# A change to a kernel

A Trainium2 kernel in raw Bass. Each change is traced through the code before it is run; then its result is given, and at the end why.

## The reference

~~~python
import numpy as np
import jax
import jax.numpy as jnp
def _softmax(x, axis=-1):
    return jax.nn.softmax(x, axis=axis)
def _gelu(x):
    return jax.nn.gelu(x, approximate=True)
def _silu(x):
    return jax.nn.silu(x)
def _sigmoid(x):
    return jax.nn.sigmoid(x)
def _layernorm(x, axis=-1, eps=1e-05):
    m = jnp.mean(x, axis=axis, keepdims=True)
    v = jnp.var(x, axis=axis, keepdims=True)
    return (x - m) / jnp.sqrt(v + eps)
def _scatter_add(tgt, idx, src, axis=0):
    return tgt.at[idx].add(src)
def _segment_sum(src, seg, n):
    return jax.ops.segment_sum(src, seg, n)
kernel_name = 'mk_adj_preln_d1_adj_r2_42ec4a'
def setup_inputs(seed: int=0):
    np.random.seed(seed)
    _w = jnp.asarray
    def _rec_inputs():
        import jax
        import jax.numpy as jnp
        _gk = jax.random.key(seed)
        x = -0.001003 + 1 * jax.random.normal(jax.random.fold_in(_gk, 1), (6144, 128), jnp.float32)
        _a = jax.random.bernoulli(jax.random.fold_in(_gk, 2), 0.000651042, (6144, 6144))
        adj = _a.astype(jnp.int32)
        return (x, adj)
    x, adj = _rec_inputs()
    def _L0_gnn_setup():
        import jax, jax.numpy as jnp
        import numpy as np
        M = 6144
        N = 6144
        D = 128
        TEMPERATURE = 0.07
        NEG_PAD = jnp.float32(-2 ** 32 + 1)
        key = jax.random.key(seed)
        k1, k2, k3, k4 = jax.random.split(key, 4)
        xx_anchor = jax.random.normal(k1, (M, D), dtype=jnp.float32)
        inp = jax.random.normal(k2, (N, D), dtype=jnp.float32)
        adj = (jax.random.uniform(k3, (M, N)) < 0.002).astype(jnp.int32)
        limit = jnp.sqrt(6.0 / (D + D)).astype(jnp.float32)
        weight = jax.random.uniform(k4, (D, D), minval=-limit, maxval=limit, dtype=jnp.float32)
        return {'xx_anchor': xx_anchor, 'input': inp, 'adj': adj, 'weight': weight}
    _L0_gnn_all = _L0_gnn_setup()
    _L0_gnn_in = {k: v for k, v in _L0_gnn_all.items() if k in ('input', 'weight')}
    del _L0_gnn_all
    return {'x': x, 'adj': adj, 'L0_gnn_input': _L0_gnn_in['input'], 'L0_gnn_weight': _L0_gnn_in['weight']}
def reference(x, adj, L0_gnn_input, L0_gnn_weight):
    import jax
    import jax.numpy as jnp
    def _L0_gnn_ref(xx_anchor, input, adj, weight):
        import jax, jax.numpy as jnp
        import numpy as np
        M = 6144
        N = 6144
        D = 128
        TEMPERATURE = 0.07
        NEG_PAD = jnp.float32(-2 ** 32 + 1)
        anchor_adj = jnp.einsum('md,de,ne->mn', xx_anchor, weight, input)
        scores = jnp.where(adj > 0, anchor_adj, NEG_PAD)
        atten = jax.nn.softmax(scores / TEMPERATURE, axis=1)
        return atten @ input
    h = jnp.maximum(_layernorm(x, axis=-1), 0.0)
    x = x + _L0_gnn_ref(h, L0_gnn_input, adj, L0_gnn_weight)
    return x
_drawn_inputs = setup_inputs
def setup_inputs(seed=0):
    import zlib
    import numpy as np
    out = dict(_drawn_inputs(seed))
    spreads = {}
    factors = {}
    for name, (base, spread) in spreads.items():
        noise = np.random.default_rng([zlib.crc32(name.encode()), seed]).standard_normal(out[name].shape)
        drawn = base * np.exp(spread * noise) if base else spread * noise
        out[name] = jnp.asarray(drawn.astype(out[name].dtype))
    for name, factor in factors.items():
        out[name] = (out[name] * factor).astype(out[name].dtype)
    return out
~~~

## The kernel

This version passes the check below. Parts that the changes do not touch are left out, as marked.

~~~python
import concourse.bass as bass
from concourse import mybir
from contextlib import ExitStack
def gnn_masked_attention_kernel(
    nc: bass.Bass,
    x: bass.AP,
    adj: bass.AP,
    nodes: bass.AP,
    weight: bass.AP,
    out: bass.AP,
):
    fp32 = mybir.dt.float32
    bf16 = mybir.dt.bfloat16
    fp16 = mybir.dt.float16
# ... lines 15 to 18 left out
    M, D = x.shape
    N = nodes.shape[0]
    P = 128
    TILES = M // P
    BLOCKS = N // P
    TURN = 512
    TURNS = N // TURN
    PER_TURN = TURN // P
    SCORE = 1024
    SCORES = N // SCORE
    CONV = 2048
    CONVS = N // CONV
    PER_CONV = CONV // SCORE
    PER_EXP = SCORE // TURN
    PARTS = 4
    PART = BLOCKS // PARTS
    PART_TURNS = TURNS // PARTS
    EXPONENT = 0xFF << 23
    NODES_TOP = 14
    LEAST_FIELD = 16
    EPS = 1e-5
    H_SCALE = 2.0 ** 12
    Y_TOP = 14
    LEAST_Y_FIELD = 101
# ... lines 43 to 55 stand in the diff
    x_v = x.rearrange("(t p) d -> t p d", p=P)
    out_v = out.rearrange("(t p) d -> t p d", p=P)
    nodes_v = nodes.rearrange("(b p) d -> p b d", p=P)
    ctx = ExitStack()
    with ctx:
        def sb(name, shape, dt):
            return ctx.enter_context(nc.sbuf_tensor(name, shape, dt))
        def pb(name, shape, dt):
            return ctx.enter_context(nc.psum_tensor(name, shape, dt))
        def sem(name):
            return ctx.enter_context(nc.semaphore(name))
        yT_hi = sb("yT_hi", [P, N], fp16)
        yT_lo = sb("yT_lo", [P, N], fp16)
        v = sb("v", [P, BLOCKS, 2, D], fp16)
        nodes_raw = sb("nodes_raw", [P, BLOCKS, D], fp32)
        probs = sb("probs", [P, 2, N], fp32)
        adj_i = sb("adj_i", [P, CONVS, CONV], int32)
# ... lines 73 to 78 stand in the diff
        x_ln = sb("x_ln", [P, 2, D], fp32)
        x_res = sb("x_res", [P, 2, D], fp32)
        fin_a = sb("fin_a", [P, 2, D], fp32)
        fin = sb("fin", [P, 2, D], fp32)
        ident = sb("ident", [P, P], fp32)
        w = sb("w", [P, D], fp32)
        wT = sb("wT", [P, D], fp32)
        minus_half = sb("minus_half", [P, 1], fp32)
        stats = sb("stats", [P, 2, 6], fp32)
        mean_var = sb("mean_var", [P, 2, 2], fp32)
        var_eps = sb("var_eps", [P, 2, 1], fp32)
        rstd = sb("rstd", [P, 2, 1], fp32)
# ... lines 91 to 97 stand in the diff
        part_max = sb("part_max", [P, PARTS], fp32)
        nodes_max = sb("nodes_max", [P, 1], fp32)
        nodes_top = sb("nodes_top", [P, 1], fp32)
        field = sb("field", [P, 1], int32)
        down = sb("down", [P, 1], int32)
        scale_bits = sb("scale_bits", [P, 1], int32)
        unscale_bits = sb("unscale_bits", [P, 1], int32)
        scale = scale_bits[:, :].bitcast(fp32)
        unscale = unscale_bits[:, :].bitcast(fp32)
        w_sum = sb("w_sum", [P, 1], fp32)
        w_top = sb("w_top", [P, 1], fp32)
# ... lines 109 to 111 left out
        y_scale_bits = sb("y_scale_bits", [P, 1], int32)
        y_unscale_bits = sb("y_unscale_bits", [P, 1], int32)
        y_scale = y_scale_bits[:, :].bitcast(fp32)
        y_unscale = y_unscale_bits[:, :].bitcast(fp32)
        exp_scale = sb("exp_scale", [P, 1], fp32)
        spread_w = sb("spread_w", [P, P], fp32)
        spread_nodes = sb("spread_nodes", [P, P], fp32)
        nodesT = probs[:, 1, :]
        ps_s = [pb(f"ps_s{i}", [P, SCORE], fp32) for i in range(2)]
        ps_t = [pb(f"ps_t{i}", [P, TURN], fp32) for i in range(BANKS)]
        ps_o = pb("ps_o", [P, 512], fp32)
        nodes_bank = ps_t[0:2]
        y_bank = [ps_t[2], ps_o]
        top_areas = [ps_s[i][:, TURN:TURN + P] for i in range(2)]
        w_in = sem("w_in")
        nodes_in = [sem(f"nodes_in{i}") for i in range(PARTS)]
        x_ln_in = [sem(f"x_ln_in{i}") for i in range(2)]
        x_res_in = [sem(f"x_res_in{i}") for i in range(2)]
        adj_in = [sem(f"adj_in{i}") for i in range(CONVS)]
        stored = [sem(f"stored{i}") for i in range(2)]
        ident_zero = sem("ident_zero")
        ident_done = sem("ident_done")
        half_done = sem("half_done")
        present_done = sem("present_done")
        absent_done = sem("absent_done")
        stats_done = sem("stats_done")
        aggr_done = sem("aggr_done")
        var_done = sem("var_done")
# ... lines 140 to 143 left out
        hT_lo_done = sem("hT_lo_done")
        turned = sem("turned")
# ... lines 146 to 158 left out
        y_bound_done = sem("y_bound_done")
        y_steps = sem("y_steps")
        scale_steps = sem("scale_steps")
        turn_freed = sem("turn_freed")
        y_made = sem("y_made")
        y_hi_done = sem("y_hi_done")
        y_lo_done = sem("y_lo_done")
        v_hi_done = sem("v_hi_done")
        v_lo_done = sem("v_lo_done")
        scores_made = sem("scores_made")
        masked = sem("masked")
# ... lines 170 to 176 stand in the diff
        inv_done = sem("inv_done")
        fin_a_done = sem("fin_a_done")
        fin_done = sem("fin_done")
        pool_waited = sem("pool_waited")
# ... lines 181 to 186 stand in the diff
            for t in range(HEAD):
                step(t, t % 2, t)
            with eng.Fori(HEAD, TILES - TAIL, 2) as i:
                step(i, 1, None)
                step(i + 1, 0, None)
            for t in range(TILES - TAIL, TILES):
                step(t, t % 2, t)
        block = ctx.enter_context(nc.Block())
        @block.sync
        def _(sp):
            def load_x(u, s):
                sp.dma_start(x_ln[:, s, :], x_v[u]).then_inc(x_ln_in[s], 16)
            def load_adj(u, c):
                sp.dma_start(adj_i[:, c, :], adj_v[u][:, c * CONV:(c + 1) * CONV]).then_inc(adj_in[c], 16)
            sp.dma_start(w[:, :], weight).then_inc(w_in, 16)
            for u in range(2):
                load_x(u, u)
            for i in range(PARTS):
                blocks = slice(i * PART, (i + 1) * PART)
                sp.dma_start(nodes_raw[:, blocks, :], nodes_v[:, blocks, :]).then_inc(nodes_in[i], 16)
            for c in range(CONVS):
                load_adj(0, c)
            sp.dma_start(x_res[:, 0, :], x_v[0]).then_inc(x_res_in[0], 16)
            for u in range(2, 4):
                sp.wait_ge(h_done, u - 1)
                load_x(u, u % 2)
            sp.wait_ge(absent_done, 1)
            load_adj(1, 0)
# ... lines 215 to 228 stand in the diff
                    s = 1 - par
                    sp.dma_start(x_res[:, s, :], x_v[t + 1]).then_inc(x_res_in[s], 16)
            steps(sp, step)
        @block.gpsimd
        def _(pool):
            nc.gpsimd.memset(ident[:, :], 0.0).then_inc(ident_zero, 1)
            nc.gpsimd.memset(minus_half[:, :], -0.5).then_inc(half_done, 1)
            pool.wait_ge(ident_zero, 1)
            nc.gpsimd.affine_select(out=ident[:, :], in_=ident[:, :], compare_op=ALU.not_equal, fill=1.0,
                                    base=0, pattern=[[-1, P]], channel_multiplier=1).then_inc(ident_done, 1)
            pool.wait_ge(half_done, 1)
            def make_h(u, s, free):
                pool.wait_ge(aggr_done, u + 1)
                pool.sem_inc(pool_waited, 1)
                nc.gpsimd.tensor_scalar(var_eps[:, s, :], mean_var[:, s, 1:2], EPS, H_SCALE ** -2, ALU.add, ALU.mult)\
                    .then_inc(var_done, 1)
                pool.wait_ge(var_done, u + 1)
                nc.gpsimd.tensor_tensor(rstd[:, s, :], var_eps[:, s, :], minus_half[:, :], ALU.pow)\
                    .then_inc(rstd_done, 1)
                pool.wait_ge(rstd_done, u + 1)
                if free:
                    pool.wait_ge(h_turned, u - 1)
                pool.sem_inc(pool_waited, 1)
                nc.gpsimd.tensor_scalar(h[:, s, :], x_ln[:, s, :], mean_var[:, s, 0:1], rstd[:, s, :],
                                        ALU.subtract, ALU.mult).then_inc(h_done, 1)
            def convert(u, c, free):
                pool.wait_ge(adj_in[c], u * 16 + 16)
                if free:
                    pool.wait_ge(masked, u * SCORES + (PER_CONV * (c + 1) - SCORES))
                pool.sem_inc(pool_waited, 1)
                nc.gpsimd.tensor_scalar(absent[:, c, :], adj_i[:, c, :], 1.0, 0.0, ALU.min, ALU.max)\
                    .then_inc(present_done, 1)
                pool.wait_ge(present_done, u * CONVS + c)
                pool.sem_inc(pool_waited, 1)
                nc.gpsimd.tensor_scalar(absent[:, c, :], absent[:, c, :], -ABSENT, ABSENT, ALU.mult, ALU.add)\
                    .then_inc(absent_done, 1)
            make_h(0, 0, False)
            make_h(1, 1, False)
            pool.wait_ge(absent_done, 1)
            convert(0, 1, False)
            convert(0, 2, False)
# ... lines 270 to 283 stand in the diff
            def hi_h(u, s):
                act.wait_ge(h_turned, u + 1)
                if not (isinstance(u, int) and u < 2):
# ... lines 287 to 309 stand in the diff
                    .then_inc(nodesT_done, 1)
                if k == PART_TURNS:
                    for u in range(2):
                        hi_h(u, u)
            act.wait_ge(y_steps, 3)
            for k in range(TURNS):
# ... lines 316 to 344 stand in the diff
            act.dma_start(out_v[TILES - 1], fin[:, last, :]).then_inc(stored[last], 16)
            for s in range(2):
                act.wait_ge(stored[s], 16 * (TILES // 2))
        @block.vector
        def _(dve):
            def x_stats(u, s):
                dve.wait_ge(x_ln_in[s], loads(u, s))
                nc.vector.bn_stats(stats[:, s, :], x_ln[:, s, :]).then_inc(stats_done, 1)
                dve.wait_ge(stats_done, u + 1)
                dve.sem_inc(dve_waited, 1)
                nc.vector.bn_aggr(mean_var[:, s, :], stats[:, s, :]).then_inc(aggr_done, 1)
            def lo_h(u, s, area):
                dve.wait_ge(hT_hi_done, u + 1)
                nc.vector.scalar_tensor_tensor(out=hT_lo[:, s, :], in0=area[:, 0:P], scalar=0.0,
                                               in1=hT_hi[:, s, :], op0=ALU.max, op1=ALU.subtract)\
                    .then_inc(hT_lo_done, 1)
            def mask(u, s, j):
                dve.wait_ge(absent_done, u * CONVS + (j // PER_CONV + 1))
                dve.wait_ge(scores_made, u * SCORES + (j + 1))
                dve.sem_inc(dve_waited, 1)
                c, part = j // PER_CONV, j % PER_CONV
                nc.vector.tensor_tensor_reduce(
                    out=probs[:, s, j * SCORE:(j + 1) * SCORE],
                    in0=ps_s[j % 2][:, :], in1=absent[:, c, part * SCORE:(part + 1) * SCORE],
                    scale=1.0, scalar=LOWEST, op0=ALU.subtract, op1=ALU.max,
                    accum_out=chunk_max[:, s, j:j + 1]).then_inc(masked, 1)
            def find_max(u, s):
                dve.wait_ge(masked, u * SCORES + SCORES)
                nc.vector.tensor_reduce(row_max[:, s, :], chunk_max[:, s, :], AX.X, ALU.max).then_inc(max_done, 1)
# ... lines 374 to 385 stand in the diff
                dve.wait_ge(recip_done, u + 1)
                nc.vector.tensor_scalar(inv_sum[:, s, :], recip[:, s, :], unscale, None, ALU.mult)\
                    .then_inc(inv_done, 1)
            def finish(u, s, free):
                dve.wait_ge(inv_done, u + 1)
                dve.wait_ge(x_res_in[s], loads(u, s))
                dve.wait_ge(pv_done, u * TURNS + TURNS)
                nc.vector.scalar_tensor_tensor(out=fin_a[:, s, :], in0=ps_o[:, 0:D], scalar=inv_sum[:, s, :],
                                               in1=x_res[:, s, :], op0=ALU.mult, op1=ALU.add)\
                    .then_inc(fin_a_done, 1)
                dve.wait_ge(fin_a_done, u + 1)
                if free:
                    dve.wait_ge(stored[s], loads(u - 2, s))
                nc.vector.scalar_tensor_tensor(out=fin[:, s, :], in0=ps_o[:, D:2 * D], scalar=inv_sum[:, s, :],
                                               in1=fin_a[:, s, :], op0=ALU.mult, op1=ALU.add)\
                    .then_inc(fin_done, 1)
            def y_lo(k):
                dve.wait_ge(y_hi_done, k + 1)
                cols = slice(k * TURN, (k + 1) * TURN)
                nc.vector.scalar_tensor_tensor(out=yT_lo[:, cols], in0=y_bank[k % 2][:, :], scalar=y_scale,
                                               in1=yT_hi[:, cols], op0=ALU.mult, op1=ALU.subtract)\
                    .then_inc(y_lo_done, 1)
            def v_lo(i):
                dve.wait_ge(v_hi_done, i + 1)
                dve.wait_ge(scale_steps, 4)
                blocks = slice(i * PART, (i + 1) * PART)
                nc.vector.scalar_tensor_tensor(out=v[:, blocks, 1, :], in0=nodes_raw[:, blocks, :], scalar=scale,
                                               in1=v[:, blocks, 0, :], op0=ALU.mult, op1=ALU.subtract)\
                    .then_inc(v_lo_done, 1)
            def y_scales():
# ... lines 416 to 423 left out
                nc.vector.tensor_scalar(y_down[:, :], y_field[:, :], float(LEAST_Y_FIELD << 23),
                                        float((2 * 127 + Y_TOP) << 23), ALU.max, ALU.subtract).then_inc(y_steps, 1)
                dve.wait_ge(y_steps, 2)
                nc.vector.tensor_scalar(y_scale_bits[:, :], y_down[:, :], -1.0, None, ALU.mult).then_inc(y_steps, 1)
                nc.vector.tensor_scalar(y_unscale_bits[:, :], y_field[:, :], float(LEAST_Y_FIELD << 23),
                                        float(Y_TOP << 23), ALU.max, ALU.subtract).then_inc(y_steps, 1)
                dve.wait_ge(y_steps, 4)
                nc.vector.tensor_scalar(exp_scale[:, :], y_unscale, 1.0 / (H_SCALE * TEMPERATURE), None, ALU.mult)\
                    .then_inc(y_steps, 1)
            def nodes_scale():
# ... lines 434 to 436 left out
                nc.vector.tensor_scalar(down[:, :], field[:, :], float(LEAST_FIELD << 23),
                                        float((2 * 127 + NODES_TOP) << 23), ALU.max, ALU.subtract)\
                    .then_inc(scale_steps, 1)
                nc.vector.tensor_scalar(unscale_bits[:, :], field[:, :], float(LEAST_FIELD << 23),
                                        float(NODES_TOP << 23), ALU.max, ALU.subtract).then_inc(scale_steps, 1)
# ... lines 442 to 453 left out
            nc.vector.tensor_scalar(spread_w[:, :], ident[:, :], 0.0, w_sum[:, :], ALU.mult, ALU.add)\
                .then_inc(w_spread, 1)
            dve.wait_ge(w_turned, 1)
            nc.vector.tensor_copy(wT[:, :], ps_o[:, 0:D]).then_inc(wT_done, 1)
            x_stats(0, 0)
            x_stats(1, 1)
            dve.wait_ge(w_sums_turned, 1)
            nc.vector.tensor_reduce(w_top[:, :], top_areas[0], AX.X, ALU.max).then_inc(w_top_done, 1)
            for i in range(PARTS):
                find_part_max(i)
                if i == 1:
                    for u in range(2):
                        lo_h(u, u, ps_s[u])
# ... lines 467 to 469 left out
            nc.vector.tensor_scalar(spread_nodes[:, :], ident[:, :], 0.0, nodes_max[:, :], ALU.mult, ALU.add)\
# ... lines 471 to 474 left out
            for k in range(TURNS):
                y_lo(k)
                if k == 1:
                    dve.wait_ge(adj_in[0], 16)
                    nc.vector.tensor_scalar(absent[:, 0, :], adj_i[:, 0, :], 0.0, ABSENT, ALU.is_le, ALU.mult)\
                        .then_inc(absent_done, 1)
                if k == 3:
                    nodes_scale()
                if k == 7:
                    x_stats(2, 0)
                if k >= 4 and k % 2 == 0:
                    mask(0, 0, k // 2 - 2)
            mask(0, 0, SCORES - 2)
# ... lines 488 to 519 stand in the diff
        def _(pe):
            def turn_h(u, s, area):
                pe.wait_ge(h_done, u + 1)
                nc.tensor.transpose(area[:, 0:P], h[:, s, :], ident[:, :]).then_inc(h_turned, 1)
            def score(s, j, i):
                part, y, q = ((hT_hi, yT_hi, 0), (hT_hi, yT_lo, 0), (hT_hi, yT_hi, 1), (hT_hi, yT_lo, 1),
                              (hT_lo, yT_hi, 0), (hT_lo, yT_hi, 1))[i]
                cols = slice(j * SCORE + q * 512, j * SCORE + (q + 1) * 512)
                made = nc.tensor.matmul(ps_s[j % 2][:, q * 512:(q + 1) * 512], part[:, s, :], y[:, cols],
                                        start=(part is hT_hi and y is yT_hi), stop=(part is hT_lo))
                if i == 5:
                    made.then_inc(scores_made, 1)
# ... lines 532 to 559 stand in the diff
            pe.wait_ge(w_spread, 1)
            nc.tensor.transpose(top_areas[0], spread_w[:, :], ident[:, :]).then_inc(w_sums_turned, 1)
            for k in range(TURNS):
                if k % PART_TURNS == 0:
                    pe.wait_ge(nodes_in[k // PART_TURNS], 16)
                if k >= 2:
                    pe.wait_ge(nodesT_done, k - 1)
                for b in range(PER_TURN):
                    made = nc.tensor.transpose(nodes_bank[k % 2][:, b * P:(b + 1) * P],
                                               nodes_raw[:, k * PER_TURN + b, :], ident[:, :])
                made.then_inc(nodes_turned, 1)
                if k == 2:
                    for u in range(2):
                        turn_h(u, u, ps_s[u])
            pe.wait_ge(nodes_spread, 1)
            nc.tensor.transpose(top_areas[1], spread_nodes[:, :], ident[:, :]).then_inc(nodes_tops_turned, 1)
            pe.wait_ge(wT_done, 1)
            for k in range(TURNS + 2):
                if k < TURNS:
                    pe.wait_ge(nodesT_done, k + 1)
                    if k >= 2:
                        pe.wait_ge(y_lo_done, k - 1)
                    nc.tensor.matmul(y_bank[k % 2][:, :], wT[:, :], nodesT[:, k * TURN:(k + 1) * TURN],
                                     start=True, stop=True).then_inc(y_made, 1)
                if k >= 3 and k % 2 == 1:
                    j = (k - 3) // 2
                    if j < 2:
                        pe.wait_ge(hT_lo_done, j + 1)
                    pe.wait_ge(y_lo_done, 2 * (j + 1))
# ... lines 589 to 634 stand in the diff
    import numpy as _np
    import concourse.bacc as _bacc
    from concourse import mybir as _mybir
    from concourse.bass_utils import run_bass_kernel_spmd as _run
    nc = _bacc.Bacc("TRN2", target_bir_lowering=False, num_devices=1)
    arrays, args = {}, []
    for name in _INS:
        a = _np.ascontiguousarray(inputs[name])
        arrays[f"in_{name}_dram"] = a
        args.append(nc.dram_tensor(f"in_{name}_dram", a.shape, _mybir.dt.from_np(a.dtype), kind="ExternalInput").ap())
# ... lines 645 to 649 left out
~~~

## The check

Each version is built for the chip and then run in the instruction-level simulator with its race detector on. The run must end, and the outputs must be finite and agree with the reference within bounds. A version can fail by a data race, a semaphore race, a deadlock, NaN or inf, wrong values, a read of memory that it has not written, or a refusal by the build. The simulator fills memory that was never written with NaN and refuses most reads of bytes that still belong to an earlier tile. The race detector takes semaphore waits and drains, with what follows from them, as order. Queue order serves between TensorE's matmuls and transposes, except in the row-tile case below; on another engine it does not order a compute instruction's write after an earlier compute instruction's read, whatever the distance. It also counts as data races, when nothing orders them, two engines on one PSUM bank and 32-partition quadrant, reads included; two matmuls from different row tiles of one tiling mode into one bank and quadrant; and two Pool instructions in which different Q7 cores both read or both write the same 16 partitions, the cores being counted from each operand's start partition. A wait on an engine's compute instruction covers its earlier compute instructions. Most reads of SBUF or PSUM bytes last written under another tensor's name are refused, padding included.

## Change 1, to the kernel above

~~~diff
--- before.py
+++ after.py
@@ -43,13 +43,18 @@
     ABSENT = 2.0 ** 64
     TEMPERATURE = 0.07
     LOWEST = -3.0e38
-    AHEAD = 2
     BANKS = 3
-    S_AT = {0: (1, 2), 2: (1, 3), 4: (1, 4), 6: (1, 5), 8: (2, 0), 10: (2, 1)}
-    E_AT = {1: (0, 3), 3: (0, 4), 5: (0, 5), 8: (1, 0), 9: (1, 1), 11: (1, 2)}
-    H_AT = 2
-    STATS_AT = 4
-    SUM_AT = 9
+    CYCLES = 3
+    CYCLE = 4
+    P_TURN = {0: 0, 1: 1, 4: 2, 5: 3, 8: 4, 9: 5}
+    MULTIPLIED = (2, 3, 6, 7, 10, 11)
+    S_AT = {2: (1, 4), 3: (1, 5), 6: (2, 0), 7: (2, 1), 10: (2, 2), 11: (2, 3)}
+    P_AT = ((0, 3), (0, 5), (1, 1))
+    D_AT = ((0, 4), (1, 0), (1, 2))
+    D_HALVES = 6
+    P_TURNS = 6
+    SUMS = 9
+    EARLY = 4
     HEAD = 3
     TAIL = 5
     adj_v = adj.rearrange("(t p) n -> t p n", p=P)
@@ -73,6 +78,8 @@
         absent = sb("absent", [P, CONVS, CONV], bf16)
         pT_hi = sb("pT_hi", [P, BANKS, TURN], fp16)
         pT_lo = sb("pT_lo", [P, BANKS, TURN], fp16)
+        split = sb("split", [P, BANKS, 2, TURN], fp16)
+        pT_dma = sb("pT_dma", [P, D_HALVES, 2 * PER_TURN, P], fp16)
         hT_hi = sb("hT_hi", [P, 2, P], fp16)
         hT_lo = sb("hT_lo", [P, 2, P], fp16)
         h = sb("h", [P, 2, D], fp32)
@@ -91,7 +98,7 @@
         chunk_max = sb("chunk_max", [P, 2, SCORES], fp32)
         row_max = sb("row_max", [P, 2, 1], fp32)
         neg_max = sb("neg_max", [P, 2, 1], fp32)
-        chunk_sum = sb("chunk_sum", [P, 2, SCORES], fp32)
+        chunk_sum = sb("chunk_sum", [P, 2, SUMS], fp32)
         row_sum = sb("row_sum", [P, 2, 1], fp32)
         recip = sb("recip", [P, 2, 1], fp32)
         inv_sum = sb("inv_sum", [P, 2, 1], fp32)
@@ -170,7 +177,10 @@
         max_done = sem("max_done")
         neg_max_done = sem("neg_max_done")
         exp_done = sem("exp_done")
-        pT_hi_done = sem("pT_hi_done")
+        exp_d_done = sem("exp_d_done")
+        turned_in = [sem(f"turned_in{i}") for i in range(D_HALVES)]
+        sp_waited = sem("sp_waited")
+        hi_done = sem("hi_done")
         pv_done = sem("pv_done")
         sum_done = sem("sum_done")
         recip_done = sem("recip_done")
@@ -181,6 +191,10 @@
         dve_waited = sem("dve_waited")
         def loads(u, s):
             return u * 8 + (16 - 8 * s)
+        def evac(t, n, at=None):
+            if at == TILES - 1 and n >= 8:
+                n -= 2
+            return t * TURNS + (n + 1 + EARLY)
         def has(at, ahead):
             return at is None or at + ahead < TILES
         def steps(eng, step):
@@ -215,14 +229,35 @@
             for n in range(1, 2 * CONVS):
                 sp.wait_ge(present_done, n)
                 load_adj(n // CONVS + 1, n % CONVS)
+            def turn_d(u, c, g, count):
+                d = c + g
+                sp.wait_ge(turn_freed, count)
+                sp.sem_inc(sp_waited, 1)
+                if not (isinstance(u, int) and u == 0):
+                    sp.wait_ge(pv_done, u * TURNS + (2 * c + g + 1 - TURNS))
+                sp.sem_inc(sp_waited, 1)
+                sp.dma_start_transpose(pT_dma[:, d, :, :], split[:, d % BANKS, :, :].rearrange("p s n -> p (s n)"))\
+                    .then_inc(turned_in[d], 16)
+            for g in range(2):
+                turn_d(0, 0, g, g + 1)
             def step(t, par, at):
-                if has(at, 3):
-                    for c in range(CONVS):
+                def next_adj(c):
+                    if has(at, 3):
                         sp.wait_ge(present_done, t * CONVS + (2 * CONVS + c))
                         load_adj(t + 3, c)
+                for g in range(2):
+                    turn_d(t, 2, g, evac(t, g - 2))
+                next_adj(0)
+                for g in range(2):
+                    turn_d(t, 4, g, evac(t, 2 + g))
+                next_adj(1)
                 if has(at, 4):
                     sp.wait_ge(h_done, t + 3)
                     load_x(t + 4, par)
+                if has(at, 1):
+                    for g in range(2):
+                        turn_d(t + 1, 0, g, evac(t, 6 + g))
+                next_adj(2)
                 if has(at, 1):
                     if at != 0:
                         sp.wait_ge(fin_done, t)
@@ -270,14 +305,14 @@
             make_h(2, 0, True)
             for c in range(CONVS):
                 convert(1, c, True)
+            convert(2, 0, True)
             def step(t, par, at):
-                if has(at, 2):
-                    convert(t + 2, 0, True)
-                if has(at, 3):
-                    make_h(t + 3, 1 - par, True)
                 if has(at, 2):
                     convert(t + 2, 1, True)
                     convert(t + 2, 2, True)
+                if has(at, 3):
+                    make_h(t + 3, 1 - par, True)
+                    convert(t + 3, 0, True)
             steps(pool, step)
         @block.scalar
         def _(act):
@@ -287,23 +322,43 @@
                     act.wait_ge(scores_made, u * SCORES - SCORES)
                 nc.scalar.activation(hT_hi[:, s, :], ps_s[s if isinstance(u, int) and u < 2 else 0][:, 0:P],
                                      ACT.Relu).then_inc(hT_hi_done, 1)
-            def exp(u, s, c):
+            def exp_p(u, s, c):
                 act.wait_ge(neg_max_done, u + 1)
                 part = probs[:, s, c * SCORE:(c + 1) * SCORE]
                 nc.scalar.activation(part, part, ACT.Exp, bias=neg_max[:, s, :], scale=exp_scale[:, :],
-                                     accum_out=chunk_sum[:, s, c:c + 1]).then_inc(exp_done, 1)
+                                     accum_out=chunk_sum[:, s, c // 2:c // 2 + 1]).then_inc(exp_done, 1)
+            def exp_d(u, s, c, g, n, free):
+                d = c + g
+                col = (2 * c + g) * TURN
+                act.wait_ge(neg_max_done, u + 1)
+                if free is not None:
+                    act.wait_ge(turn_freed, free)
+                nc.scalar.activation(ps_t[n % BANKS][:, :], probs[:, s, col:col + TURN], ACT.Exp,
+                                     bias=neg_max[:, s, :], scale=exp_scale[:, :],
+                                     accum_out=chunk_sum[:, s, 3 + d:4 + d]).then_inc(exp_d_done, 1)
+            def hi_d(u, c, g, n):
+                d = c + g
+                act.wait_ge(exp_d_done, u * D_HALVES + (d + 1))
+                if d >= BANKS:
+                    act.wait_ge(turned_in[d - BANKS], u * 16 + 16)
+                elif not (isinstance(u, int) and u == 0):
+                    act.wait_ge(turned_in[d + BANKS], u * 16)
+                nc.scalar.activation(split[:, d % BANKS, 0, :], ps_t[n % BANKS][:, :], ACT.Copy)\
+                    .then_inc(hi_done, 1)
             def v_hi(i):
                 if i == 0:
                     act.wait_ge(scale_steps, 4)
                 blocks = slice(i * PART, (i + 1) * PART)
                 nc.scalar.activation(v[:, blocks, 0, :], nodes_raw[:, blocks, :], ACT.Copy, scale=scale)\
                     .then_inc(v_hi_done, 1)
-            def hi(u, k, early):
-                act.wait_ge(turned, u * TURNS + (k + 1))
-                if not early:
-                    act.wait_ge(pv_done, u * TURNS + (k + 1 - BANKS))
-                nc.scalar.activation(pT_hi[:, k % BANKS, :], ps_t[k % BANKS][:, :], ACT.Copy)\
-                    .then_inc(pT_hi_done, 1)
+            def hi_p(t, k, at):
+                p = P_TURN[k]
+                act.wait_ge(turned, t * P_TURNS + (p + 1))
+                if p >= BANKS:
+                    act.wait_ge(pv_done, t * TURNS + (MULTIPLIED[p - BANKS] + 1))
+                elif at != 0:
+                    act.wait_ge(pv_done, t * TURNS + (MULTIPLIED[p + BANKS] + 1 - TURNS))
+                nc.scalar.activation(pT_hi[:, p % BANKS, :], ps_t[k % BANKS][:, :], ACT.Copy).then_inc(hi_done, 1)
             for k in range(TURNS):
                 act.wait_ge(nodes_turned, k + 1)
                 nc.scalar.activation(nodesT[:, k * TURN:(k + 1) * TURN], nodes_bank[k % 2][:, :], ACT.Copy)\
@@ -316,29 +371,42 @@
                 act.wait_ge(y_made, k + 1)
                 nc.scalar.activation(yT_hi[:, k * TURN:(k + 1) * TURN], y_bank[k % 2][:, :], ACT.Copy, scale=y_scale)\
                     .then_inc(y_hi_done, 1)
-            for c in range(2):
-                exp(0, 0, c)
             for i in range(2):
                 v_hi(i)
-            exp(0, 0, 2)
-            for k in range(AHEAD):
-                hi(0, k, True)
+            for g in range(2):
+                exp_d(0, 0, 0, g, g - 4, None)
+            for g in range(2):
+                hi_d(0, 0, g, g - 4)
+            exp_p(0, 0, 1)
+            for g in range(2):
+                exp_d(0, 0, 2, g, g - 2, 1 if g else None)
+            for g in range(2):
+                hi_d(0, 2, g, g - 2)
             def step(t, par, at):
-                for k in range(TURNS):
-                    if k == H_AT + 1 and has(at, 2):
+                nxt = 1 - par
+                for z in range(CYCLES):
+                    hi_p(t, CYCLE * z, at)
+                    ahead, c = P_AT[z]
+                    if has(at, ahead):
+                        exp_p(t + ahead, (par + ahead) % 2, c)
+                    hi_p(t, CYCLE * z + 1, at)
+                    if z == 0 and at != 0:
+                        act.wait_ge(fin_done, t)
+                        act.dma_start(out_v[t - 1], fin[:, nxt, :]).then_inc(stored[nxt], 16)
+                    ahead, c = D_AT[z]
+                    if has(at, ahead):
+                        s = (par + ahead) % 2
+                        for g in range(2):
+                            n = CYCLE * z + 2 + g
+                            exp_d(t + ahead, s, c, g, n, evac(t, n - BANKS))
+                        if z == 0 and has(at, 2):
+                            hi_h(t + 2, par)
+                        for g in range(2):
+                            hi_d(t + ahead, c, g, CYCLE * z + 2 + g)
+                    elif z == 0 and has(at, 2):
                         hi_h(t + 2, par)
-                    if k + AHEAD < TURNS:
-                        hi(t, k + AHEAD, at == 0 and k + AHEAD < BANKS)
-                    elif has(at, 1):
-                        hi(t + 1, k + AHEAD - TURNS, False)
-                    if k in E_AT and has(at, E_AT[k][0]):
-                        ahead, c = E_AT[k]
-                        exp(t + ahead, (par + ahead) % 2, c)
-                    if at == 0 and k in (2, 6):
-                        v_hi(2 + k // 6)
-                    if k == 2 and at != 0:
-                        act.wait_ge(fin_done, t)
-                        act.dma_start(out_v[t - 1], fin[:, 1 - par, :]).then_inc(stored[1 - par], 16)
+                    if at == 0 and z < 2:
+                        v_hi(2 + z)
             steps(act, step)
             act.wait_ge(fin_done, TILES)
             last = (TILES - 1) % 2
@@ -374,12 +442,19 @@
                 dve.wait_ge(max_done, u + 1)
                 nc.vector.tensor_scalar(neg_max[:, s, :], row_max[:, s, :], exp_scale[:, :], -1.0, ALU.mult, ALU.mult)\
                     .then_inc(neg_max_done, 1)
-            def lo(u, k):
-                dve.wait_ge(pT_hi_done, u * TURNS + (k + 1))
-                nc.vector.tensor_tensor(pT_lo[:, k % BANKS, :], ps_t[k % BANKS][:, :],
-                                        pT_hi[:, k % BANKS, :], ALU.subtract).then_inc(turn_freed, 1)
+            def lo_p(t, k, at):
+                n, p = k, P_TURN[k]
+                dve.wait_ge(hi_done, evac(t, n, at))
+                nc.vector.tensor_tensor(pT_lo[:, p % BANKS, :], ps_t[n % BANKS][:, :], pT_hi[:, p % BANKS, :],
+                                        ALU.subtract).then_inc(turn_freed, 1)
+            def lo_d(c, g, n, count):
+                d = c + g
+                dve.wait_ge(hi_done, count)
+                nc.vector.tensor_tensor(split[:, d % BANKS, 1, :], ps_t[n % BANKS][:, :], split[:, d % BANKS, 0, :],
+                                        ALU.subtract).then_inc(turn_freed, 1)
             def invert_sum(u, s):
-                dve.wait_ge(exp_done, u * SCORES + SCORES)
+                dve.wait_ge(exp_done, u * 3 + 3)
+                dve.wait_ge(exp_d_done, u * D_HALVES + D_HALVES)
                 nc.vector.reduce_sum(row_sum[:, s, :], chunk_sum[:, s, :], AX.X).then_inc(sum_done, 1)
                 dve.wait_ge(sum_done, u + 1)
                 nc.vector.reciprocal(recip[:, s, :], row_sum[:, s, :]).then_inc(recip_done, 1)
@@ -488,32 +563,38 @@
             mask(0, 0, SCORES - 1)
             find_max(0, 0)
             mask(1, 1, 0)
+            for g in range(2):
+                lo_d(0, g, g - 4, g + 1)
             v_lo(0)
-            lo(0, 0)
+            for j in range(1, 4):
+                mask(1, 1, j)
             def step(t, par, at):
                 nxt = 1 - par
-                for k in range(TURNS):
-                    if k == 0 and at != 0:
-                        finish(t - 1, nxt, at is None or at > 2)
-                    if k == 1 and has(at, 1) and at == 0:
-                        mask(1, 1, 1)
-                    if k - 1 in S_AT and has(at, S_AT[k - 1][0]):
-                        ahead, j = S_AT[k - 1]
-                        mask(t + ahead, (par + ahead) % 2, j)
-                        if j == SCORES - 1:
-                            find_max(t + 1, nxt)
-                    if k == H_AT + 1 and has(at, 2):
-                        lo_h(t + 2, par, ps_s[0])
-                    if k + 1 < TURNS:
-                        lo(t, k + 1)
-                    elif has(at, 1):
-                        lo(t + 1, 0)
-                    if k == STATS_AT and has(at, 3):
-                        x_stats(t + 3, nxt)
-                    if k == SUM_AT:
-                        invert_sum(t, par)
-                    if at == 0 and k in (2, 5, 8):
-                        v_lo(1 + k // 3)
+                if at != 0:
+                    finish(t - 1, nxt, at is None or at > 2)
+                for z in range(CYCLES):
+                    ahead, c = ((0, 2), (0, 4), (1, 0))[z]
+                    if has(at, ahead):
+                        for g in range(2):
+                            n = CYCLE * z - 2 + g
+                            lo_d(c, g, n, evac(t, n))
+                    lo_p(t, CYCLE * z, at)
+                    for q in range(2):
+                        ahead, j = S_AT[CYCLE * z + 2 + q]
+                        if has(at, ahead):
+                            mask(t + ahead, (par + ahead) % 2, j)
+                            if j == SCORES - 1:
+                                if has(at, 2):
+                                    lo_h(t + 2, par, ps_s[0])
+                                find_max(t + ahead, (par + ahead) % 2)
+                        if q == 0:
+                            lo_p(t, CYCLE * z + 1, at)
+                            if z == 1 and has(at, 3):
+                                x_stats(t + 3, nxt)
+                            if z == 2:
+                                invert_sum(t, par)
+                            if at == 0:
+                                v_lo(1 + z)
             steps(dve, step)
             finish(TILES - 1, (TILES - 1) % 2, True)
         @block.tensor
@@ -532,28 +613,36 @@
             def scores_ready(u, j):
                 if not (isinstance(u, int) and u == 0 and j < 2):
                     pe.wait_ge(masked, u * SCORES + (j - 1))
-            def turn_ready(u, k, early):
-                if k % PER_EXP == 0:
-                    pe.wait_ge(exp_done, u * SCORES + (k // PER_EXP + 1))
-                if not early:
-                    pe.wait_ge(turn_freed, u * TURNS + (k + 1 - BANKS))
-            def turn(s, k, b):
-                col = k * TURN + b * P
-                made = nc.tensor.transpose(ps_t[k % BANKS][:, b * P:(b + 1) * P], probs[:, s, col:col + P],
-                                           ident[:, :])
-                if b == PER_TURN - 1:
-                    made.then_inc(turned, 1)
-            def product_hi(k, b):
-                blk = k * PER_TURN + b
-                nc.tensor.matmul(ps_o[:, 0:2 * D], pT_hi[:, k % BANKS, b * P:(b + 1) * P],
-                                 v[:, blk, :, :].rearrange("p s d -> p (s d)"),
-                                 start=(blk == 0), stop=(blk == BLOCKS - 1), skip_group_check=True)
-            def product_lo(k, b):
-                blk = k * PER_TURN + b
-                made = nc.tensor.matmul(ps_o[:, 0:D], pT_lo[:, k % BANKS, b * P:(b + 1) * P], v[:, blk, 0, :],
-                                        start=False, stop=(blk == BLOCKS - 1), skip_group_check=True)
-                if b == PER_TURN - 1:
-                    made.then_inc(pv_done, 1)
+            def turn(t, par, k, at):
+                if k % 2 == 0:
+                    pe.wait_ge(exp_done, t * 3 + (P_TURN[k] // 2 + 1))
+                pe.wait_ge(turn_freed, evac(t, 5 if at == TILES - 1 and k == 9 else k - BANKS))
+                for b in range(PER_TURN):
+                    col = (k + 2) * TURN + b * P
+                    made = nc.tensor.transpose(ps_t[k % BANKS][:, b * P:(b + 1) * P], probs[:, par, col:col + P],
+                                               ident[:, :])
+                made.then_inc(turned, 1)
+            def product(t, par, k, at):
+                if at == 0 and k % PART_TURNS == 0:
+                    pe.wait_ge(v_lo_done, k // PART_TURNS + 1)
+                if k in MULTIPLIED:
+                    p = MULTIPLIED.index(k)
+                    pe.wait_ge(turn_freed, evac(t, k - 2, at))
+                    hi = [pT_hi[:, p % BANKS, b * P:(b + 1) * P] for b in range(PER_TURN)]
+                    lo = [pT_lo[:, p % BANKS, b * P:(b + 1) * P] for b in range(PER_TURN)]
+                else:
+                    d = k // CYCLE * 2 + k % 2
+                    pe.wait_ge(turned_in[d], t * 16 + 16)
+                    hi = [pT_dma[:, d, b, :] for b in range(PER_TURN)]
+                    lo = [pT_dma[:, d, PER_TURN + b, :] for b in range(PER_TURN)]
+                area = ps_o
+                for b in range(PER_TURN):
+                    blk = k * PER_TURN + b
+                    nc.tensor.matmul(area[:, 0:2 * D], hi[b], v[:, blk, :, :].rearrange("p s d -> p (s d)"),
+                                     start=(blk == 0), stop=(blk == BLOCKS - 1), skip_group_check=True)
+                    made = nc.tensor.matmul(area[:, 0:D], lo[b], v[:, blk, 0, :],
+                                            start=False, stop=(blk == BLOCKS - 1), skip_group_check=True)
+                made.then_inc(pv_done, 1)
             pe.wait_ge(ident_done, 1)
             pe.wait_ge(w_in, 16)
             nc.tensor.transpose(ps_o[:, 0:D], w[:, :], ident[:, :]).then_inc(w_turned, 1)
@@ -589,46 +678,34 @@
                     scores_ready(0, j)
                     for i in range(6):
                         score(0, j, i)
-            for j in range(2):
+            for j in range(4):
                 scores_ready(1, j)
                 for i in range(6):
                     score(1, j, i)
-            for k in range(AHEAD):
-                turn_ready(0, k, True)
-                for b in range(PER_TURN):
-                    turn(0, k, b)
+            def scores(t, par, k, at):
+                ahead, j = S_AT[k]
+                if has(at, ahead):
+                    scores_ready(t + ahead, j)
+                    if j == 0:
+                        pe.wait_ge(hT_lo_done, t + 3)
+                    for i in range(6):
+                        score((par + ahead) % 2, j, i)
             def step(t, par, at):
-                nxt = 1 - par
-                for k in range(TURNS):
-                    if k + AHEAD < TURNS:
-                        turn_ready(t, k + AHEAD, at == 0 and k + AHEAD < BANKS)
-                        turning = (par, k + AHEAD)
-                    elif has(at, 1):
-                        turn_ready(t + 1, k + AHEAD - TURNS, False)
-                        turning = (nxt, k + AHEAD - TURNS)
-                    else:
-                        turning = None
-                    if turning:
-                        for b in range(PER_TURN):
-                            turn(*turning, b)
-                    if k in S_AT and has(at, S_AT[k][0]):
-                        ahead, j = S_AT[k]
-                        scores_ready(t + ahead, j)
-                        if k == H_AT + 2 and has(at, 2):
-                            pe.wait_ge(hT_lo_done, t + 3)
-                        for i in range(6):
-                            score((par + ahead) % 2, j, i)
-                    if k == H_AT and has(at, 2):
-                        pe.wait_ge(masked, t * SCORES + (SCORES + 3))
+                for z in range(CYCLES):
+                    k = CYCLE * z
+                    turn(t, par, k, at)
+                    scores(t, par, k + 2, at)
+                    turn(t, par, k + 1, at)
+                    if z == 0 and at != 0:
+                        pe.wait_ge(fin_done, t)
+                    for q in range(2):
+                        product(t, par, k + q, at)
+                    scores(t, par, k + 3, at)
+                    if z == 0 and has(at, 2):
+                        pe.wait_ge(masked, t * SCORES + (SCORES + 5))
                         turn_h(t + 2, par, ps_s[0])
-                    if k == 0 and at != 0:
-                        pe.wait_ge(fin_done, t)
-                    pe.wait_ge(turn_freed, t * TURNS + (k + 1))
-                    if at == 0 and k % PART_TURNS == 0:
-                        pe.wait_ge(v_lo_done, k // PART_TURNS + 1)
-                    for b in range(PER_TURN):
-                        product_hi(k, b)
-                        product_lo(k, b)
+                    for q in range(2, CYCLE):
+                        product(t, par, k + q, at)
             steps(pe, step)
 _INS = ["x", "adj", "L0_gnn_input", "L0_gnn_weight"]
 def kernel(**inputs):
~~~

### Trace

1. Hunks in order.
   - Constants: a tile becomes three cycles of four turns, with new order tables.
   - Buffers: `split`, `pT_dma`, and `chunk_sum` with 9 columns.
   - Semaphores: `exp_d_done`, `turned_in[6]`, `sp_waited`, `hi_done`.
   - `evac` counts `turn_freed` and `hi_done`.
   - SP: `turn_d` transposes `split` into `pT_dma`, mixed with adj and x loads.
   - Pool: `convert(u,0)` moves one step earlier and `make_h` moves later.
   - ACT: `exp_p` in place, `exp_d` into `ps_t`, then `hi_d` and `hi_p`.
   - DVE: `lo_p`, `lo_d`, a new mask order, later `lo_h`.
   - PE: six turns per tile and one `product` for both sources.

2. Space. `split` adds 6144 B and `pT_dma` 12288 B. The printed buffers come to about 194000 B per partition, against roughly 208 KiB usable on the Trainium skill's SBUF page. PSUM holds 4 + 3 + 1 = 8 banks, unchanged.

3. Do the columns map correctly? `exp_d` uses `(2 * c + g) * TURN` with c = 0, 2, 4, giving turns 0,1,4,5,8,9. `turn` uses `(k + 2) * TURN` with k = 0,1,4,5,8,9, giving turns 2,3,6,7,10,11, which is `MULTIPLIED`. In `product`, `d = k // CYCLE * 2 + k % 2` maps 0,1,4,5,8,9 to 0..5, equal to `c + g`. Sums land in columns 0..2 from `c // 2` and 3..8 from `3 + d`, so all nine are written before the reduce.

4. Does `evac` agree with the increments? `evac(0,-4)` is 1. DVE frees -4,-3 in the prelude, then per step -2,-1,0,1,2,3,4,5,6,7,8,9. `evac(t,9)` = 12t+14 and `evac(t+1,-2)` = 12t+15, contiguous. ACT's `hi_done` order is -4,-3,-2,-1, then 0,1,2,3,...,10,11, where 10,11 are the next tile's -2,-1. The last tile skips 6 and 7, and `n -= 2` turns 8,9 into 12t+11 and 12t+12, the final counts. Banks `n % 3` also agree, since 10,11 and -2,-1 both give 1,2.

5. Bank reuse in `ps_t`. Turn k waits for use k-3: k=0 for -3, k=5 for 2, k=9 for 6. On tile 47 it waits for 5, and bank 0 was last used by n=3, freed earlier. `exp_d` at n=2,3,6,7,10,11 waits `evac(t, n - BANKS)`. Each DVE free follows `hi_done`, so the ACT read is covered too, and no two engines meet in one bank.

6. The prelude writes n=-4 to bank 2 and n=-3 to bank 0 with no free wait. Bank 2 was `y_bank[0]`, read last by `y_lo(10)`. `act.wait_ge(neg_max_done, u + 1)` follows all y_lo calls on DVE, and y_lo(10) had waited for y_hi. Banks 0 and 1 were last read by ACT's own nodesT copies; the y matmuls wait `nodesT_done` and ACT waits `y_made` 12, so this write after a read is semaphore-ordered. n=-1 reuses bank 2 and waits `turn_freed` 1.

7. `split`. Slot d % 3 is shared by d and d+3. `hi_d` for d=3 of tile u waits `turned_in[0]` at 16u+16; for d=0 it waits `turned_in[3]` at 16u. DVE's half follows through `hi_done`. The DMA waits `turn_freed`, which covers both halves. The six semaphores each have one DMA in flight: the next into slot d waits `pv_done` for that product, which itself waited `turned_in[d]`. No partial counts can mix.

8. `pT_dma`: `turn_d(u,c,g)` waits `pv_done` 12(u-1)+2c+g+1, exactly product 2c+g of the previous tile. `pT_hi`: p=3 waits product 2, p=5 product 6, and p=0 the previous tile's product 7. `lo_p` inherits these.

9. Is the DMA transpose legal? Source and destination are SBUF, fp16, 128 partitions, with 2048-byte offsets, issued from SP. Every transpose is on SP, so the warning about two transposing streams does not apply. Source [128,1024] gives eight 128-blocks: four hi, four lo, as `PER_TURN + b` reads. The Trainium skill does not say how the builder shapes a three-dimensional output; the natural block form fits.

10. `probs` rewrite. `mask(t+2,1)` follows `lo_p(4)` and `lo_p(5)`, which imply turns 0,1 are complete. `mask(t+2,3)` follows `lo_p(9)`, past turns 4,5. Chunks 0 and 2 were read by `exp_d` in step t-1. `mask(t+1,4)` and `mask(t+1,5)` follow the end of tile t-1's reads. In the prelude, `mask(1,1,1..3)` overwrite nodesT after `scores_made`, later than every y matmul on PE. `chunk_max` is safe, since DVE waited `max_done` after the reduce.

11. Could `chunk_sum` or `neg_max` be overwritten early? `exp_d(t+1,0)` waits `evac(t,3)`, a DVE instruction after `invert_sum(t-1)`. `find_max(t+1)` follows `invert_sum(t-1)`, which waited for both exponential counts. `inv_sum` was read by the second finish; `lo_p(t,0)` follows a PE turn that itself came after the earlier `fin_done` wait.

12. Score and h path. `turn_h(t+2)` waits `masked` 6t+11, which is `mask(t+1,4)`, the last reader of `ps_s[0]`. DVE then waits in `lo_h` before find_max; ACT reaches `hi_h` after `exp_d` n=2,3, needing `evac` -1 and 0, already behind DVE. `score(t+2,0)` waits `hT_lo_done` t+3. `hi_h` waits `scores_made` 6(t+1), covering tile t's reads. No cycle.

13. Pool and SP as a possible deadlock. `convert(t+2,1)` needs mask (t+1,3) from step t-1 and the load from SP step t-1. `convert(t+2,2)` needs mask (t+1,5). `make_h(t+3)` needs x_stats in cycle 1, whose load was in SP step t-1. `convert(t+3,0)` needs mask (t+2,1). SP's `present_done` waits 3t+6, 3t+7, 3t+8 match converts (t+2,c), because tile 0's first convert, on DVE, does not count. In the prelude SP reaches `turn_d(0,0,0)` after `present_done` 5, which needs only masks of tile 0, so ACT's wait on `turned_in[0]` ends.

14. v halves: v_hi(2), v_hi(3) end ACT cycles 0 and 1. v_lo(1..3) follow lo_p(1), lo_p(5), lo_p(9). PE needs parts 1,2,3 at products 3,6,9, each after its turns are issued. Product 9 waits for v_lo(3), and `hi_p(9)` needs only product 6. This closes.

15. Order and ends. `exp_done` runs 1 in the prelude, then 3t+2, 3t+3, 3t+4, matching turns 4, 8 and the next tile's 0. Products run 0..11, so block 0's `start` is first in `ps_o`, after `fin_done` t. The loop runs 3..42, 40 tiles in pairs, starting odd with par 1. Tile 47 issues no n=6,7 and its waits agree.

16. Weighing: no fault followed from the printed lines. The riskiest new access is the transpose into `pT_dma`, closed by the `turn_freed` wait before it, the `pv_done` wait on reuse and the `turned_in[d]` wait before the product. The remaining doubt is the builder's acceptance and layout of that transpose. The forecast is a pass.

Verdict before the run: it passes the check (chance of passing: 83 in 100).

### Result

The version passed the check. It also gave the right result on a Trainium2 chip.

## Why change 1 passed

A near version failed with a data race:

~~~text
PsumBankConflict: PSUM bank conflict (core 0): DVE READ(ps_o) and the earlier PE WRITE(ps_o) both use PSUM bank 7, partitions 0-31, and nothing orders them: the earlier instruction is PE instruction #320 and engine DVE is only synchronized with PE instructions through #298.
Prior Instruction I-3136 :  PE Matmult out=[dt.float32@ps_o_set+256:[[512, 128], [1, 128]]] in=[dt.float16@v_set+2816:[[12288, 128], [1, 128]], dt.float16@pT_lo_set+384:[[1536, 128], [1, 128]]] start_tensor_calc=False stop_tensor_calc=False tile_size=(128, 128) tile_position=(0, 0)  update:S[pv_done]++1
[cut]
~~~

From that version to this one (the hunks that bear on the fault; 8 others are left out):

~~~diff
--- before.py
+++ after.py
@@ -132,6 +131,4 @@
         y_bank = [ps_t[2], ps_o]
         top_areas = [ps_s[i][:, TURN:TURN + P] for i in range(2)]
-        def out_area(s):
-            return ps_o[:, s * 2 * D:(s + 1) * 2 * D]
         w_in = sem("w_in")
         nodes_in = [sem(f"nodes_in{i}") for i in range(PARTS)]
@@ -468,5 +466,5 @@
                 dve.wait_ge(x_res_in[s], loads(u, s))
                 dve.wait_ge(pv_done, u * TURNS + TURNS)
-                nc.vector.scalar_tensor_tensor(out=fin_a[:, s, :], in0=out_area(s)[:, 0:D], scalar=inv_sum[:, s, :],
+                nc.vector.scalar_tensor_tensor(out=fin_a[:, s, :], in0=ps_o[:, 0:D], scalar=inv_sum[:, s, :],
                                                in1=x_res[:, s, :], op0=ALU.mult, op1=ALU.add)\
                     .then_inc(fin_a_done, 1)
@@ -474,5 +472,5 @@
                 if free:
                     dve.wait_ge(stored[s], loads(u - 2, s))
-                nc.vector.scalar_tensor_tensor(out=fin[:, s, :], in0=out_area(s)[:, D:2 * D], scalar=inv_sum[:, s, :],
+                nc.vector.scalar_tensor_tensor(out=fin[:, s, :], in0=ps_o[:, D:2 * D], scalar=inv_sum[:, s, :],
                                                in1=fin_a[:, s, :], op0=ALU.mult, op1=ALU.add)\
                     .then_inc(fin_done, 1)
@@ -640,5 +636,5 @@
                     hi = [pT_dma[:, d, b, :] for b in range(PER_TURN)]
                     lo = [pT_dma[:, d, PER_TURN + b, :] for b in range(PER_TURN)]
-                area = out_area(par)
+                area = ps_o
                 for b in range(PER_TURN):
                     blk = k * PER_TURN + b
@@ -687,23 +683,28 @@
                 for i in range(6):
                     score(1, j, i)
+            def scores(t, par, k, at):
+                ahead, j = S_AT[k]
+                if has(at, ahead):
+                    scores_ready(t + ahead, j)
+                    if j == 0:
+                        pe.wait_ge(hT_lo_done, t + 3)
+                    for i in range(6):
+                        score((par + ahead) % 2, j, i)
             def step(t, par, at):
-                for k in range(TURNS):
-                    if k in P_TURN:
-                        turn(t, par, k, at)
-                    if k == H_AT and has(at, 2):
+                for z in range(CYCLES):
+                    k = CYCLE * z
+                    turn(t, par, k, at)
+                    scores(t, par, k + 2, at)
+                    turn(t, par, k + 1, at)
+                    if z == 0 and at != 0:
+                        pe.wait_ge(fin_done, t)
+                    for q in range(2):
+                        product(t, par, k + q, at)
+                    scores(t, par, k + 3, at)
+                    if z == 0 and has(at, 2):
                         pe.wait_ge(masked, t * SCORES + (SCORES + 5))
                         turn_h(t + 2, par, ps_s[0])
-                    if k in S_AT and has(at, S_AT[k][0]):
-                        ahead, j = S_AT[k]
-                        scores_ready(t + ahead, j)
-                        if j == 0:
-                            pe.wait_ge(hT_lo_done, t + 3)
-                        for i in range(6):
-                            score((par + ahead) % 2, j, i)
-                    if k == 0 and (at is None or at > 1):
-                        pe.wait_ge(fin_done, t - 1)
-                    if at == 0 and k % PART_TURNS == 0:
-                        pe.wait_ge(v_lo_done, k // PART_TURNS + 1)
-                    product(t, par, k, at)
+                    for q in range(2, CYCLE):
+                        product(t, par, k + q, at)
             steps(pe, step)
 _INS = ["x", "adj", "L0_gnn_input", "L0_gnn_weight"]
~~~

The easiest place to break is `ps_o`, the single accumulator bank, where tile t's products follow the reads that finish tile t-1. Every product uses `area = ps_o`. Before product 0, PE runs `pe.wait_ge(fin_done, t)`, which is met only when `finish(t - 1, ...)` has made its second read. In the other direction, `finish` waits `pv_done` at `u * TURNS + TURNS`, and PE adds no product between that count and its own wait.

The near version split the bank with `out_area(s)` and waited only `pe.wait_ge(fin_done, t - 1)`, with no such wait at all for tile 1. The halves hold different columns but share one bank. The message shows PE writing `ps_o_set+256`, the second half, with `v_set+2816` (block 11) and `pT_lo_set+384` (slot 0, b = 3). That is the last matmul of product 2 in an odd tile, likely tile 1. The DVE read is likely `finish` of tile 0, ordered only through PE #298 while the write is #320.

The rule comes from the message and the PSUM skill page: two engines need ordering per bank and quadrant, even at disjoint columns. The page reports such pairs raising `PSUM_COLLISION` on trn2; the near version on a chip is not run.

The trace in hindsight. The forecast was right. Step 15 decided it, in one clause: block 0's `start` comes "after `fin_done` t". It left out the reverse side, the `pv_done` wait inside `finish`, and step 16 ranked the transpose as riskiest rather than this bank. The counts in steps 4, 5, 8, 12, 13 and 15 recompute as written. Step 9 rested on a guess about the three-dimensional transpose output; the build, the simulator pass and the correct chip result settle that doubt. Step 2's total covers printed buffers only, with some lines left out; the accepted build settles the space.

To carry over. When a change splits one PSUM bank between the tile being accumulated and the tile being read out, check that a wait still keeps the two engines apart; disjoint columns in the same bank and quadrant do not.
